# TensorE keep-awake matmuls at the end of the projection phase, and the order of gate, up and score matmuls in the attention phase

A Trainium2 kernel in raw Bass, reviewed for correctness before it was run.

## The reference

~~~python
import numpy as np
import jax
import jax.numpy as jnp
def _softmax(x, axis=-1):
    return jax.nn.softmax(x, axis=axis)
def _gelu(x):
    return jax.nn.gelu(x, approximate=True)
def _silu(x):
    return jax.nn.silu(x)
def _sigmoid(x):
    return jax.nn.sigmoid(x)
def _layernorm(x, axis=-1, eps=1e-05):
    m = jnp.mean(x, axis=axis, keepdims=True)
    v = jnp.var(x, axis=axis, keepdims=True)
    return (x - m) / jnp.sqrt(v + eps)
def _scatter_add(tgt, idx, src, axis=0):
    return tgt.at[idx].add(src)
def _segment_sum(src, seg, n):
    return jax.ops.segment_sum(src, seg, n)
kernel_name = 'mk_recurrent_d2_jaxref_r8_56ee85'
def setup_inputs(seed: int=0):
    np.random.seed(seed)
    _w = jnp.asarray
    def _L0_attn_setup():
        import jax, jax.numpy as jnp
        import numpy as np
        import math
        N_HEAD = 8
        N_EMBD = 128
        HEAD_DIM = N_EMBD // N_HEAD // 2
        LAYER_IDX = 4
        LAMBDA_INIT = 0.8 - 0.6 * math.exp(-0.3 * LAYER_IDX)
        RMS_EPS = float(jnp.finfo(jnp.float32).eps)
        LN_EPS = 1e-05
        def rmsnorm(x):
            return x * jax.lax.rsqrt(jnp.mean(x * x, axis=-1, keepdims=True) + RMS_EPS)
        def layernorm(x):
            mu = jnp.mean(x, axis=-1, keepdims=True)
            var = jnp.mean(jnp.square(x - mu), axis=-1, keepdims=True)
            return (x - mu) * jax.lax.rsqrt(var + LN_EPS)
        def rope_tables(T, dim, dtype):
            inv_freq = 1.0 / 10000.0 ** (np.arange(0, dim, 2, dtype=np.float32) / dim)
            t = np.arange(T, dtype=np.float32)
            freqs = np.outer(t, inv_freq)
            return (jnp.asarray(np.cos(freqs), dtype), jnp.asarray(np.sin(freqs), dtype))
        def apply_rotary(x, cos, sin):
            d = x.shape[-1] // 2
            x1, x2 = (x[..., :d], x[..., d:])
            c = cos[None, :, None, :]
            s = sin[None, :, None, :]
            return jnp.concatenate([x1 * c + x2 * s, -x1 * s + x2 * c], axis=-1)
        key = jax.random.key(seed)
        ks = jax.random.split(key, 9)
        B, T, C = (4, 256, N_EMBD)
        scale = 1.0 / math.sqrt(C)
        return {'x': jax.random.normal(ks[0], (B, T, C), jnp.float32), 'Wq': jax.random.normal(ks[1], (C, C), jnp.float32) * scale, 'Wk': jax.random.normal(ks[2], (C, C), jnp.float32) * scale, 'Wv': jax.random.normal(ks[3], (C, C), jnp.float32) * scale, 'Wproj': jax.random.normal(ks[4], (C, C), jnp.float32) * scale, 'lq1': jax.random.normal(ks[5], (HEAD_DIM,), jnp.float32) * 0.1, 'lk1': jax.random.normal(ks[6], (HEAD_DIM,), jnp.float32) * 0.1, 'lq2': jax.random.normal(ks[7], (HEAD_DIM,), jnp.float32) * 0.1, 'lk2': jax.random.normal(ks[8], (HEAD_DIM,), jnp.float32) * 0.1}
    _L0_attn_in = _L0_attn_setup()
    def _L0_ffn_setup():
        import jax, jax.numpy as jnp
        import numpy as np
        BLOCK = 16
        _GRID = jnp.array([0.0, 0.5, 1.0, 1.5, 2.0, 3.0, 4.0, 6.0], dtype=jnp.float32)
        _MID = jnp.array([0.25, 0.75, 1.25, 1.75, 2.5, 3.5, 5.0], dtype=jnp.float32)
        def fp4_quant_dequant(x):
            shape = x.shape
            xb = x.reshape(shape[:-1] + (shape[-1] // BLOCK, BLOCK))
            scale = jnp.max(jnp.abs(xb), axis=-1, keepdims=True) / 6.0
            scale = jnp.maximum(scale, jnp.float32(1e-12))
            xn = xb / scale
            idx = jnp.searchsorted(_MID, jnp.abs(xn))
            q = _GRID[idx] * jnp.sign(xn) * scale
            return q.reshape(shape)
        def fp4_linear(x, w):
            xq = fp4_quant_dequant(x)
            wq = fp4_quant_dequant(w)
            return jnp.einsum('bsk,nk->bsn', xq, wq)
        key = jax.random.key(seed)
        k1, k2, k3, k4 = jax.random.split(key, 4)
        H, I = (128, 352)
        x = jax.random.normal(k1, (4, 512, H), dtype=jnp.float32)
        w_gate = jax.random.normal(k2, (I, H), dtype=jnp.float32) * 0.02
        w_up = jax.random.normal(k3, (I, H), dtype=jnp.float32) * 0.02
        w_down = jax.random.normal(k4, (H, I), dtype=jnp.float32) * 0.02
        return {'x': x, 'w_gate': w_gate, 'w_up': w_up, 'w_down': w_down}
    _L0_ffn_in = _L0_ffn_setup()
    def _L1_attn_setup():
        import jax, jax.numpy as jnp
        import numpy as np
        NUM_HEADS = 16
        EPS = 1e-12
        def _l2norm(t):
            n = jnp.linalg.norm(t, axis=-1, keepdims=True)
            return t / jnp.maximum(n, EPS)
        key = jax.random.key(seed)
        ks = jax.random.split(key, 5)
        N, C, d = (16, 128, 128)
        x = jax.random.normal(ks[0], (N, C, d), dtype=jnp.float32)
        Wq = jax.random.normal(ks[1], (d, d), dtype=jnp.float32) * 0.02
        Wk = jax.random.normal(ks[2], (d, d), dtype=jnp.float32) * 0.02
        Wv = jax.random.normal(ks[3], (d, d), dtype=jnp.float32) * 0.02
        Wo = jax.random.normal(ks[4], (d, d), dtype=jnp.float32) * 0.02
        norm_const = 0.5 * jnp.ones((1, NUM_HEADS, 1, 1), dtype=jnp.float32)
        return {'x': x, 'Wq': Wq, 'Wk': Wk, 'Wv': Wv, 'Wo': Wo, 'norm_const': norm_const}
    _L1_attn_in = _L1_attn_setup()
    def _L1_ffn_setup():
        import jax, jax.numpy as jnp
        import numpy as np
        TOP_K = 2
        key = jax.random.key(seed)
        k0, k1, k2, k3, k4 = jax.random.split(key, 5)
        B, S, H, I, E = (1, 512, 128, 256, 8)
        hidden_states = jax.random.normal(k0, (B, S, H), dtype=jnp.float32)
        wg = jax.random.normal(k1, (E, H), dtype=jnp.float32) * 0.02
        w1 = jax.random.normal(k2, (E, I, H), dtype=jnp.float32) * 0.02
        w3 = jax.random.normal(k3, (E, I, H), dtype=jnp.float32) * 0.02
        w2 = jax.random.normal(k4, (E, H, I), dtype=jnp.float32) * 0.02
        return {'hidden_states': hidden_states, 'wg': wg, 'w1': w1, 'w3': w3, 'w2': w2}
    _L1_ffn_in = _L1_ffn_setup()
    _d = {'L0_attn_x': _L0_attn_in['x'], 'L0_attn_Wq': _L0_attn_in['Wq'], 'L0_attn_Wk': _L0_attn_in['Wk'], 'L0_attn_Wv': _L0_attn_in['Wv'], 'L0_attn_Wproj': _L0_attn_in['Wproj'], 'L0_attn_lq1': _L0_attn_in['lq1'], 'L0_attn_lk1': _L0_attn_in['lk1'], 'L0_attn_lq2': _L0_attn_in['lq2'], 'L0_attn_lk2': _L0_attn_in['lk2'], 'L0_ffn_w_gate': _L0_ffn_in['w_gate'], 'L0_ffn_w_up': _L0_ffn_in['w_up'], 'L0_ffn_w_down': _L0_ffn_in['w_down'], 'L1_attn_Wq': _L1_attn_in['Wq'], 'L1_attn_Wk': _L1_attn_in['Wk'], 'L1_attn_Wv': _L1_attn_in['Wv'], 'L1_attn_Wo': _L1_attn_in['Wo'], 'L1_attn_norm_const': _L1_attn_in['norm_const'], 'L1_ffn_wg': _L1_ffn_in['wg'], 'L1_ffn_w1': _L1_ffn_in['w1'], 'L1_ffn_w3': _L1_ffn_in['w3'], 'L1_ffn_w2': _L1_ffn_in['w2']}
    _x0 = _d['L0_attn_x']
    _d['L0_attn_x'] = jax.random.normal(jax.random.fold_in(jax.random.key(seed), 1), (4, 1024, 128), dtype=_x0.dtype)
    del _x0
    return _d
def reference(L0_attn_x, L0_attn_Wq, L0_attn_Wk, L0_attn_Wv, L0_attn_Wproj, L0_attn_lq1, L0_attn_lk1, L0_attn_lq2, L0_attn_lk2, L0_ffn_w_gate, L0_ffn_w_up, L0_ffn_w_down, L1_attn_Wq, L1_attn_Wk, L1_attn_Wv, L1_attn_Wo, L1_attn_norm_const, L1_ffn_wg, L1_ffn_w1, L1_ffn_w3, L1_ffn_w2):
    def _L0_attn_ref(x, Wq, Wk, Wv, Wproj, lq1, lk1, lq2, lk2):
        import jax, jax.numpy as jnp
        import numpy as np
        import math
        N_HEAD = 8
        N_EMBD = 128
        HEAD_DIM = N_EMBD // N_HEAD // 2
        LAYER_IDX = 4
        LAMBDA_INIT = 0.8 - 0.6 * math.exp(-0.3 * LAYER_IDX)
        RMS_EPS = float(jnp.finfo(jnp.float32).eps)
        LN_EPS = 1e-05
        def rmsnorm(x):
            return x * jax.lax.rsqrt(jnp.mean(x * x, axis=-1, keepdims=True) + RMS_EPS)
        def layernorm(x):
            mu = jnp.mean(x, axis=-1, keepdims=True)
            var = jnp.mean(jnp.square(x - mu), axis=-1, keepdims=True)
            return (x - mu) * jax.lax.rsqrt(var + LN_EPS)
        def rope_tables(T, dim, dtype):
            inv_freq = 1.0 / 10000.0 ** (np.arange(0, dim, 2, dtype=np.float32) / dim)
            t = np.arange(T, dtype=np.float32)
            freqs = np.outer(t, inv_freq)
            return (jnp.asarray(np.cos(freqs), dtype), jnp.asarray(np.sin(freqs), dtype))
        def apply_rotary(x, cos, sin):
            d = x.shape[-1] // 2
            x1, x2 = (x[..., :d], x[..., d:])
            c = cos[None, :, None, :]
            s = sin[None, :, None, :]
            return jnp.concatenate([x1 * c + x2 * s, -x1 * s + x2 * c], axis=-1)
        B, T, C = x.shape
        H, hd = (N_HEAD, HEAD_DIM)
        q = (x @ Wq.T).reshape(B, T, 2 * H, hd)
        k = (x @ Wk.T).reshape(B, T, 2 * H, hd)
        v = (x @ Wv.T).reshape(B, T, H, 2 * hd)
        cos, sin = rope_tables(T, hd, x.dtype)
        q = apply_rotary(rmsnorm(q), cos, sin)
        k = apply_rotary(rmsnorm(k), cos, sin)
        q = jnp.transpose(q, (0, 2, 1, 3)) * (1.0 / math.sqrt(hd))
        k = jnp.transpose(k, (0, 2, 1, 3))
        v = jnp.transpose(v, (0, 2, 1, 3))
        scores = jnp.einsum('bhqd,bhkd->bhqk', q, k)
        causal = jnp.tril(jnp.ones((T, T), bool))
        scores = jnp.where(causal[None, None], scores, -jnp.inf)
        attn = jax.nn.softmax(scores.astype(jnp.float32), axis=-1).astype(scores.dtype)
        attn = attn.reshape(B, H, 2, T, T)
        lam1 = jnp.exp(jnp.sum(lq1 * lk1))
        lam2 = jnp.exp(jnp.sum(lq2 * lk2))
        lam = lam1 - lam2 + LAMBDA_INIT
        attn = attn[:, :, 0] - lam * attn[:, :, 1]
        out = jnp.einsum('bhqk,bhkd->bhqd', attn, v)
        out = layernorm(out) * (1.0 - LAMBDA_INIT)
        out = jnp.transpose(out, (0, 2, 1, 3)).reshape(B, T, C)
        return out @ Wproj.T
    def _L0_ffn_ref(x, w_gate, w_up, w_down):
        import jax, jax.numpy as jnp
        import numpy as np
        BLOCK = 16
        _GRID = jnp.array([0.0, 0.5, 1.0, 1.5, 2.0, 3.0, 4.0, 6.0], dtype=jnp.float32)
        _MID = jnp.array([0.25, 0.75, 1.25, 1.75, 2.5, 3.5, 5.0], dtype=jnp.float32)
        def fp4_quant_dequant(x):
            shape = x.shape
            xb = x.reshape(shape[:-1] + (shape[-1] // BLOCK, BLOCK))
            scale = jnp.max(jnp.abs(xb), axis=-1, keepdims=True) / 6.0
            scale = jnp.maximum(scale, jnp.float32(1e-12))
            xn = xb / scale
            idx = jnp.searchsorted(_MID, jnp.abs(xn))
            q = _GRID[idx] * jnp.sign(xn) * scale
            return q.reshape(shape)
        def fp4_linear(x, w):
            xq = fp4_quant_dequant(x)
            wq = fp4_quant_dequant(w)
            return jnp.einsum('bsk,nk->bsn', xq, wq)
        gate = fp4_linear(x, w_gate)
        y = fp4_linear(x, w_up)
        h = jax.nn.silu(gate) * y
        return fp4_linear(h, w_down)
    def _L1_attn_ref(x, Wq, Wk, Wv, Wo, norm_const):
        import jax, jax.numpy as jnp
        import numpy as np
        NUM_HEADS = 16
        EPS = 1e-12
        def _l2norm(t):
            n = jnp.linalg.norm(t, axis=-1, keepdims=True)
            return t / jnp.maximum(n, EPS)
        N, C, d = x.shape
        H = NUM_HEADS
        hd = d // H
        def proj(W):
            return (x @ W.T).reshape(N, C, H, hd).transpose(0, 2, 1, 3)
        q = _l2norm(proj(Wq))
        k = _l2norm(proj(Wk))
        v = proj(Wv)
        v = v / jnp.power(jnp.float32(C), jax.nn.sigmoid(norm_const))
        kv = jnp.einsum('nhcd,nhce->nhde', k, v)
        attn = jnp.einsum('nhcd,nhde->nhce', q, kv)
        out = attn.transpose(0, 2, 1, 3).reshape(N, C, d)
        return out @ Wo.T
    def _L1_ffn_ref(hidden_states, wg, w1, w3, w2):
        import jax, jax.numpy as jnp
        import numpy as np
        TOP_K = 2
        orig_shape = hidden_states.shape
        H = orig_shape[-1]
        E = wg.shape[0]
        x = hidden_states.reshape(-1, H)
        router_logits = x @ wg.T
        probs = jax.nn.softmax(router_logits, axis=-1)
        topk_w, topk_idx = jax.lax.top_k(probs, TOP_K)
        topk_w = topk_w / jnp.sum(topk_w, axis=-1, keepdims=True)
        expert_w = jnp.sum(jax.nn.one_hot(topk_idx, E, dtype=x.dtype) * topk_w[..., None], axis=1)
        h1 = jnp.einsum('th,eih->tei', x, w1)
        h3 = jnp.einsum('th,eih->tei', x, w3)
        y = jnp.einsum('tei,ehi->teh', jax.nn.silu(h1) * h3, w2)
        out = jnp.einsum('te,teh->th', expert_w, y)
        return out.reshape(orig_shape)
    x = L0_attn_x
    xn = _layernorm(x, axis=-1)
    s = _L0_attn_ref(xn, L0_attn_Wq, L0_attn_Wk, L0_attn_Wv, L0_attn_Wproj, L0_attn_lq1, L0_attn_lk1, L0_attn_lq2, L0_attn_lk2)
    g = _silu(_L0_ffn_ref(xn, L0_ffn_w_gate, L0_ffn_w_up, L0_ffn_w_down))
    x = x + s * g
    xn = _layernorm(x, axis=-1)
    s = _L1_attn_ref(xn, L1_attn_Wq, L1_attn_Wk, L1_attn_Wv, L1_attn_Wo, L1_attn_norm_const)
    g = _silu(_L1_ffn_ref(xn, L1_ffn_wg, L1_ffn_w1, L1_ffn_w3, L1_ffn_w2))
    x = x + s * g
    return x
_drawn_inputs = setup_inputs
def setup_inputs(seed=0):
    import zlib
    import numpy as np
    out = dict(_drawn_inputs(seed))
    spreads = {'L1_attn_norm_const': (0.5, 0.6)}
    factors = {'L0_attn_Wq': 8.0,
     'L0_attn_Wk': 8.0,
     'L0_attn_Wv': 8.0,
     'L0_attn_Wproj': 8.0,
     'L0_attn_lq1': 8.0,
     'L0_attn_lk1': 8.0,
     'L0_attn_lq2': 8.0,
     'L0_attn_lk2': 8.0,
     'L0_ffn_w_gate': 8.0,
     'L0_ffn_w_up': 8.0,
     'L0_ffn_w_down': 8.0,
     'L1_attn_Wq': 8.0,
     'L1_attn_Wk': 8.0,
     'L1_attn_Wv': 8.0,
     'L1_attn_Wo': 8.0,
     'L1_ffn_wg': 8.0,
     'L1_ffn_w1': 8.0,
     'L1_ffn_w3': 8.0,
     'L1_ffn_w2': 8.0}
    for name, (base, spread) in spreads.items():
        noise = np.random.default_rng([zlib.crc32(name.encode()), seed]).standard_normal(out[name].shape)
        drawn = base * np.exp(spread * noise) if base else spread * noise
        out[name] = jnp.asarray(drawn.astype(out[name].dtype))
    for name, factor in factors.items():
        out[name] = (out[name] * factor).astype(out[name].dtype)
    return out
~~~

## The kernel before

This version passed the check below.

Parts that the change does not touch are left out, as marked.

~~~python
import math
from contextlib import ExitStack, contextmanager
import numpy as np
import concourse.bass as bass
from concourse import mybir
F32 = mybir.dt.float32
F16 = mybir.dt.float16
U32 = mybir.dt.uint32
ALU = mybir.AluOpType
ACT = mybir.ActivationFunctionType
AX = mybir.AxisListType
ds = bass.ds
P = 128
BATCH, T, C = 4, 1024, 128
TILES = BATCH * T // P
GT = 4
GROUPS = TILES // GT
GN = GT * P
HEADS0 = 8
SUB = 2 * HEADS0
HD = 8
QUADS = 4
PAIRS = QUADS // 2
RB = P // QUADS
KB = T // P
QC = 512
NQC = T // QC
INNER = 352
BLK = 16
ICH = [(0, 128), (128, 128), (256, 96)]
HEADS1 = 16
EXPERTS, EI = 8, 256
TB = T // P
FIRST, EARLIER = BATCH - 1, BATCH - 2
ROOM = BATCH * TB
PLACES = EXPERTS * (ROOM + 1)
SEEN = (FIRST * 2 * T + EXPERTS * (P - 1)) // P
ROW = C + 2
BODY = 6
TRIO = BODY // 2
BODIES = -(-((BATCH * 2 * T + EXPERTS * (P - 1)) // P) // BODY)
HELD = ((EARLIER * 2 * T - EXPERTS * (P - 1) + P - 1) // P) // BODY
WHOLE = ((FIRST * 2 * T - EXPERTS * (P - 1) + P - 1) // P) // TRIO
PARTS = 4
PARTS_OF = PARTS * EXPERTS
LISTS = (0, HELD * BODY, BODIES * BODY)
LIST = LISTS[2] - LISTS[1]
SOON = 5
BLANK = 11
SPARE = BODY * P
ROUND_MAGIC = 1.5 * 2.0 ** 23
LAMBDA_INIT = 0.8 - 0.6 * math.exp(-0.3 * 4)
RMS_EPS = float(np.finfo(np.float32).eps)
LN_EPS = 1e-5
# ... lines 55 to 68 left out
def phase(nc, label, carried=()):
    sems = list(carried)
    with ExitStack() as ctx:
        def sb(name, cols, dt=F32):
            return ctx.enter_context(nc.sbuf_tensor(f"{label}_{name}", [P, cols], dt))[:, :]
        def bank(name, banks=1, dt=F32):
            return ctx.enter_context(nc.psum_tensor(f"{label}_{name}", [P, banks * (512 if dt == F32 else 1024)], dt))[:, :]
        def sem(name):
            sems.append(nc.alloc_semaphore(name=f"{label}_{name}"))
# ... lines 78 to 85 left out
def project_phase(nc, io, m):
    with phase(nc, "project") as (sb, bank, sem), ExitStack() as ctx:
        HQK = 2 * SUB
# ... lines 89 to 137 left out
        def by_head(x):
            return x.rearrange("p (t n d) -> p t n d", t=GT, d=HD // 2)
        def run(eng, body, after=lambda u: None):
            def turn(u, odd, inner=False):
                body(*[(u + d, (odd + d) % 2) if inner or 0 <= u + d < GROUPS else None for d in (2, 1, 0, -1)])
            for u in range(-2, 1):
                turn(u, u % 2)
                after(u)
            with eng.Fori(0, GROUPS // 2 - 2) as it:
                turn(2 * it + 1, 1, True)
                turn(2 * it + 2, 0, True)
            for u in range(GROUPS - 3, GROUPS + 1):
                turn(u, u % 2)
                after(u)
        def qk_home(group, q):
            g, odd = group
            dst = m.qk[:, ds((g - odd) * (QUADS * T) + q * 2 * T, 2 * T)].rearrange("p (w n) -> p w n", w=2)
            return dst[:, :, odd * GN:(odd + 1) * GN], ps_turn[q % 2].rearrange("p (w n) -> p w n", w=2)
        LAST_GROUP = (GROUPS - 1, (GROUPS - 1) % 2)
        block = ctx.enter_context(nc.Block())
        @block.vector
        def _(dve):
            def body(a, b, c, d):
                if a:
                    statistics(a)
# ... lines 163 to 248 left out
            def keep_last(q):
                dve.wait_ge(qk_turned[q], GROUPS)
                dst, turned_qk = qk_home(LAST_GROUP, q)
                nc.vector.tensor_copy(dst, turned_qk).then_inc(qk_kept[q], 1)
            def small_factors():
# ... lines 254 to 260 left out
                nc.vector.tensor_reduce(lam_sum, lam_prod.rearrange("p (a d) -> p a d", d=HD), AX.X, ALU.add).then_inc(lam_step, 1)
            def after(u):
                if u == -2:
                    centre_values()
                    dve.wait_ge(ident_made, 1)
                    nc.vector.tensor_copy(m.ident16, m.ident).then_inc(ident_made, 1)
                if u == -1:
                    dve.wait_ge(fp4_in, 16 * 7)
                    round_weights(0, 3)
                if u == GROUPS - 1:
                    round_weights(5, FP4_PARTS)
                    small_factors()
                if u == GROUPS:
                    keep_last(1)
                    dve.wait_ge(w_turned, 2)
# ... lines 276 to 286 left out
            fp4_buf = fp4_amax, fp4_scale, fp4_inverse, fp4_power
            run(dve, body, after)
        @block.sync
        def _(sp):
# ... lines 291 to 301 left out
            sp.dma_start(m.norm_in, io["L1_attn_norm_const"].rearrange("a h b c -> (a h b c)").partition_broadcast(P)).then_inc(small_in, 16)
            with sp.Fori(0, GROUPS // 2) as it:
                for half in range(2):
                    sp.wait_ge(normed, 2 * it + half + 1)
                    sp.dma_start(m.xn[:, ds((2 * it + half) * GN, GN)], xn[half]).then_inc(xn_saved[half], 16)
            for half in range(2):
                sp.wait_ge(xn_saved[half], 16 * GROUPS // 2)
            sp.wait_ge(small_in, 16 * 5)
        @block.gpsimd
        def _(pool):
            def body(a, b, c, d):
                if c:
                    g, odd = c
# ... lines 315 to 337 left out
            nc.gpsimd.affine_select(out=heads, in_=heads, compare_op=ALU.is_ge, fill=0.0, base=HD - 1,
                                    pattern=[[HD, HEADS1], [0, HD]], channel_multiplier=-1)
            run(pool, body)
        @block.scalar
        def _(act):
# ... lines 343 to 346 left out
            def square(group, h):
# ... lines 348 to 353 left out
                nc.scalar.activation(dst[:, odd * GT + h * GT // 2:odd * GT + (h + 1) * GT // 2],
                                     qkv4[:, tiles, 2 * C:3 * C].rearrange("p t (w d) -> p t w d", d=C // PAIRS),
                                     ACT.Copy).then_inc(v_kept[h], 1)
            def body(a, b, c, d):
                if b:
                    square(b, 0)
# ... lines 360 to 397 left out
            act.dma_start(m.rope.rearrange("p (t k) -> p t k", k=HD),
                          io["rope"].rearrange("(t p) k -> p t k", p=P)).then_inc(rope_in, 16)
            def after(u):
                if u == GROUPS - 2:
                    act.wait_ge(small_in, 16 * 5)
                    nc.scalar.activation(norm_exp, m.norm_in, ACT.Exp, scale=-1.0).then_inc(norm_raised, 1)
            act.wait_ge(eps_made, 1)
            nc.scalar.activation(warm, m.eps_ln, ACT.Sqrt)
            run(act, body, after)
        @block.tensor
        def _(pe):
            def stay_awake(n):
                for _ in range(n):
                    nc.tensor.matmul(ps_w[:, 0:P], m.ident, m.ident, start=True, stop=True)
            def turn_quads(group, quads):
                g, odd = group
                for q in quads:
                    if q >= 2:
                        pe.wait_ge(qk_kept[q - 2], g + 1)
                    else:
                        once(pe, qk_kept[q + 2], g)
                    for w in range(2):
                        for j in range(GT):
                            src = parts[odd][w][:, j * SUB * RB + q * P:j * SUB * RB + (q + 1) * P]
                            ins = nc.tensor.transpose(ps_turn[q % 2][:, w * GN + j * P:w * GN + (j + 1) * P], src, m.ident16)
                    ins.then_inc(qk_turned[q], 1)
            def body(a, b, c, d):
                if b:
                    g, odd = b
                    if isinstance(g, int) and g == 0:
                        pe.wait_ge(v_centred, 1)
                    pe.wait_ge(xt_kept, g + 1)
                    for h in range(2):
                        once(pe, half_turned[h], g)
                        once(pe, v_kept[h], g)
                        for j in range(h * GT // 2, (h + 1) * GT // 2):
                            ins = nc.tensor.matmul(qkv4[:, j, 0:3 * C], xn_t[odd][:, j * P:(j + 1) * P],
                                                   m.att_w[:, 0:3 * C], start=True, stop=True)
                        ins.then_inc(qkv_made[h], 1)
                if d:
                    g, odd = d
                    if isinstance(g, int) and g == 0:
                        pe.wait_ge(ident_made, 2)
                    pe.wait_ge(low_doubled, g + 1)
                    turn_quads(d, range(2))
                    if c:
                        stay_awake(6)
                        turn_quads(d, range(2, QUADS))
                if a:
                    g, odd = a
                    if not d:
                        stay_awake(12)
                    pe.wait_ge(normed, g + 1)
                    once(pe, xt_kept, g)
                    for j in range(GT):
                        ins = nc.tensor.transpose(ps_xt[:, j * P:(j + 1) * P], xn[odd][:, j * P:(j + 1) * P], m.ident)
                    ins.then_inc(x_turned, 1)
                if d and not c:
                    pe.wait_ge(fp4_step[7], 1)
                    turn_weights(0)
                    turn_weights(1)
                    turn_quads(d, range(2, QUADS))
                    pe.wait_ge(w_kept[0], 1)
                    turn_weights(2)
            def turn_weights(j):
                at = 0
                for src, rows, cols in jobs[j]:
                    ins = nc.tensor.transpose(ps_of[j][0:cols, at:at + rows], src, m.ident[0:rows, 0:rows])
                    at += rows
                ins.then_inc(w_turned, 1)
            pe.wait_ge(ident_made, 1)
            run(pe, body)
def chunk_units():
    units = []
    for qc in range(NQC):
        def seg(j, at=0):
            off = max(0, j * P - qc * QC)
            return j, off, at, QC - off
        first = qc * QC // P
        units += [(qc, [seg(j)]) for j in range(first + 1)]
        units += [(qc, [seg(first + 1), seg(first + 3, QC - P)]), (qc, [seg(first + 2)])]
    return units
UNITS = chunk_units()
NU = len(UNITS)
LAST = [max(u for u, unit in enumerate(UNITS) if unit[0] == qc) for qc in range(NQC)]
FP4_PARTS = 7
def fp4_part(nc, dve, part, src, buf, out, floor, steps, count):
    amax, scale, inverse, power = buf
    blocks = src.rearrange("p (b k) -> p b k", k=BLK)
    outb = out.rearrange("p (b k) -> p b k", k=BLK)
    if part == 0:
        return nc.vector.tensor_reduce(amax, blocks, AX.X, ALU.max, apply_absolute_value=True).then_inc(steps[0], 1)
    dve.wait_ge(steps[part - 1], count)
    if part == 1:
        nc.vector.tensor_scalar(scale, amax, -1.0 / 6.0, -floor, ALU.mult, ALU.min).then_inc(steps[6], 1)
        dve.wait_ge(steps[6], count)
        return nc.vector.reciprocal(inverse, scale).then_inc(steps[1], 1)
    if part == 2:
        return nc.vector.scalar_tensor_tensor(out=outb, in0=blocks, scalar=-FP4_SHRINK, in1=bcast(inverse, 2, BLK),
                                              op0=ALU.mult, op1=ALU.mult).then_inc(steps[2], 1)
    if part == 3:
        return nc.vector.scalar_tensor_tensor(out=power, in0=out, scalar=FP4_SLOPE, in1=out, op0=ALU.mult,
                                              op1=ALU.mult).then_inc(steps[3], 1)
    if part == 4:
        return nc.vector.scalar_tensor_tensor(out=out, in0=power, scalar=FP4_BASE, in1=out, op0=ALU.add,
                                              op1=ALU.add).then_inc(steps[4], 1)
    if part == 5:
        return nc.vector.scalar_tensor_tensor(out=out, in0=power, scalar=FP4_BASE, in1=out, op0=ALU.add,
                                              op1=ALU.subtract).then_inc(steps[5], 1)
    return nc.vector.tensor_tensor(outb, outb, bcast(scale, 2, BLK), ALU.mult)
HEAD_SCALE = 1.0 / (2 * HD * (1.0 - LAMBDA_INIT) ** 2)
def normalise_heads(eng, m, u, rec, y):
    n = T // RB
    by_pair = y.rearrange("p (c w d) -> p c w d", w=PAIRS, d=2 * HD)
    for w in range(PAIRS):
        heads = m.ao[:, u * T + w * n * 2 * HD:u * T + (w + 1) * n * 2 * HD].rearrange("p (c d) -> p c d", d=2 * HD)
        ins = eng.tensor_tensor(by_pair[:, :, w], heads, bcast(rec[:, w * n:(w + 1) * n], 2, 2 * HD), ALU.mult)
    return ins
def attention_phase(nc, io, m):
    with phase(nc, "attend") as (sb, bank, sem), ExitStack() as ctx:
        ITER = BATCH * QUADS // 2
        STEPS = 2 * NU
        TICKS = 4 * STEPS
        LATE = TICKS + 49
        FIRST_REC = TICKS + 12
        LAG = 3
        PROBS = 10
        qk_slot = [sb(f"qk_slot{i}", 2 * T, F16) for i in range(2)]
        v_slot = [sb(f"v_slot{i}", KB * QUADS * RB) for i in range(2)]
        prob = [sb(f"prob{i}", 2 * QC) for i in range(PROBS)]
        NOB = QC // RB
        o_t = [sb(f"o_t{i}", QC) for i in range(NQC)]
        rden, o_scaled = sb("rden", NOB), [sb(f"o_scaled{i}", NOB * 2 * HD) for i in range(NQC)]
        xq, xq_t = sb("xq", GN), sb("xq_t", GN)
        x_buf = [sb(f"xq_{n}", GN // BLK) for n in ("amax", "scale", "inverse")] + [sb("xq_power", GN)]
        th, h, hq = sb("gate_tanh", INNER), sb("hidden", INNER), sb("hq", INNER)
        h_buf = [sb(f"hq_{n}", INNER // BLK) for n in ("amax", "scale", "inverse")] + [sb("hq_power", INNER)]
        hq_t = sb("hq_t", 3 * P)
        ty = sb("down_tanh", P)
        AO, NH = 2 * KB * RB, 2 * KB * RB // (2 * HD)
        head_sq = sb("head_square", AO)
        first_dev, first_rec, first_y = sb("first_dev", 2 * NH), sb("first_rec", 2 * NH), v_slot[0]
# ... lines 540 to 562 left out
        GATE, HIDDEN, DOWN, CHUNK = 3, 7, 9, 11
        PERIOD = STEPS // GT
        ORDER = [("x", 0)]
        for k in range(STEPS):
            if k % PERIOD == GATE:
                ORDER.append(("gate", k // PERIOD))
            ORDER += [("scores", k, 0), ("scores", k, 1)]
        PLACE = {use: i for i, use in enumerate(ORDER)}
# ... lines 571 to 574 left out
        def at_tile(n, step, tick):
            i, rest = divmod(n - 4 * step - tick, 4 * PERIOD)
            return i if rest == 0 and 0 <= i < GT else None
        def run(eng, place):
            def body(it, first=False):
                for n in range(TICKS):
                    place(it, n)
                    if not first and n + TICKS <= LATE:
                        place(it - 1, n + TICKS)
            body(0, True)
            with eng.Fori(1, ITER - 1) as it:
                body(it)
            body(ITER - 1)
            for n in range(TICKS, LATE + 1):
                place(ITER - 1, n)
# ... lines 590 to 665 left out
        def _(act):
# ... lines 667 to 682 left out
            def place(it, n):
# ... lines 684 to 689 left out
                if (i := at_tile(n, DOWN + 1, 0)) is not None:
                    act.wait_ge(down_made, 4 * it + i + 1)
                    nc.scalar.activation(ty, ps_f[:, 0:P], ACT.Tanh, scale=0.25).then_inc(ty_made, 1)
                    if isinstance(it, int) and it == ITER - 1 and i >= GT - 2:
                        first_heads_dev(i - (GT - 2))
            run(act, place)
        @block.vector
        def _(dve):
# ... lines 698 to 784 left out
            nc.vector.tensor_tensor(mask, mask, bcast(m.norm_div, 2, HD), ALU.mult)
            run(dve, place)
        @block.tensor
        def _(pe):
# ... lines 789 to 807 left out
            def turn_first(tiles, count):
# ... lines 809 to 811 left out
                ins.then_inc(x_turned, 1)
            def stay_awake(n):
                for _ in range(n):
                    nc.tensor.matmul(ps_o[:, 0:P], m.ident, m.ident, start=True, stop=True)
            def scores(it, k, pair):
                slot, u = divmod(k, NU)
                qc, segs = UNITS[u]
                first = isinstance(it, int) and it == 0
                qk = m.qk[:, slot * 2 * T:(slot + 1) * 2 * T] if first else qk_slot[slot]
                if u == 0:
                    once(pe, qk_staged[slot], 16 * it)
                wait_free(it, "scores", k, pair)
                dst = buffer("scores", k, pair)
                for j, off, at, cols in segs:
                    for s in range(2):
                        rows = slice(RB * (2 * pair + s), RB * (2 * pair + s + 1))
                        ins = nc.tensor.matmul(dst[:, s * QC + at:s * QC + at + cols], qk[rows, T + j * P:T + (j + 1) * P],
                                               qk[rows, qc * QC + off:(qc + 1) * QC], start=True, stop=True)
                ins.then_inc(s_made[u][pair], 1)
            def values(it, k):
                slot, u = divmod(k, NU)
                qc, segs = UNITS[u]
                if u == 0:
                    pe.wait_ge(v_staged[slot], it + 1)
                if segs[0][0] == 0:
                    if qc >= 1:
                        pe.wait_ge(o_kept[qc - 1], 2 * it + slot + 1)
                    else:
                        once(pe, o_kept[NQC - 1], 2 * it + slot)
                if segs[0][0] * P >= qc * QC:
                    pe.wait_ge(masked[u], 2 * (2 * it + slot + 1))
                else:
                    pe.wait_ge(exp_made[u][1], 2 * it + slot + 1)
                for j, off, at, cols in segs:
                    for s in range(QUADS):
                        ins = nc.tensor.matmul(ps_o[RB * s:RB * (s + 1), off:QC], v4[slot][:, j, s],
                                               probs(k, s // 2)[:, s % 2, at:at + cols],
                                               start=j == 0, stop=u in LAST and (j, off, at, cols) == segs[-1])
                ins.then_inc(pv_made[u], 1)
            def gate(it, i):
                first = isinstance(it, int) and it == 0
                pe.wait_ge(xt_kept, 1 if first and i == 0 else it + 2)
                wait_free(it, "gate", i)
                nc.tensor.matmul(buffer("gate", i)[:, 0:INNER], xq_t[:, i * P:(i + 1) * P], m.gu_w[:, 0:INNER], start=True,
                                 stop=True).then_inc(gate_made, 1)
            def up(it, i):
                nc.tensor.matmul(buffer("gate", i)[:, QC:QC + INNER], xq_t[:, i * P:(i + 1) * P], m.gu_w[:, INNER:2 * INNER],
                                 start=True, stop=True).then_inc(up_made, 1)
            def turn_hidden(it, i):
                if isinstance(it, int) and it == 0 and i == 0:
                    pe.wait_ge(xt_kept, 2)
                pe.wait_ge(hq_made, 4 * it + i + 1)
                once(pe, g_made, 4 * it + i)
                for c, (s, r) in enumerate(ICH):
                    ins = nc.tensor.transpose(ps_f[0:r, c * P:(c + 1) * P], hq[:, s:s + r], m.ident)
                ins.then_inc(h_turned, 1)
            def down(it, i):
                pe.wait_ge(h_kept, 4 * it + i + 1)
                for c, (s, r) in enumerate(ICH):
                    ins = nc.tensor.matmul(ps_f[:, 0:P], hq_t[0:r, c * P:(c + 1) * P], m.down_w[0:r, c * P:(c + 1) * P],
                                           start=c == 0, stop=c == 2)
                ins.then_inc(down_made, 1)
            def place(it, n):
                k, tick = divmod(n, 4)
                first = isinstance(it, int) and it == 0
                if k < STEPS:
                    alone = k % PERIOD == GATE
                    if n == 0 and not first:
                        turn_x(it)
                    if n == 6 and first:
                        stay_awake(6)
                        turn_first(range(1), 1)
                    if n == 10 and first:
                        stay_awake(6)
                    if n == 23 and first:
                        turn_first(range(1, GT), 2)
                    if tick == 0:
                        if alone:
                            gate(it, k // PERIOD)
                        scores(it, k, 0)
                        if alone:
                            up(it, k // PERIOD)
                        scores(it, k, 1)
                if tick == 2 and 0 <= k - LAG < STEPS:
                    values(it, k - LAG)
                if (i := at_tile(n, HIDDEN, 3)) is not None:
                    turn_hidden(it, i)
                if (i := at_tile(n, DOWN, 3)) is not None:
                    down(it, i)
            run(pe, place)
            pe.wait_ge(exp_made[NU - 1][1], 2 * ITER)
            pe.wait_ge(h_made, 4 * ITER)
            for _ in range(14):
                nc.tensor.matmul(ring[0][:, 0:P], m.ident, m.ident, start=True, stop=True)
ROUTE_STEPS = 15
WORD_STEPS = 7
SQUARE = 32
LIST_STEPS = 8
def load_tile(sp, m, s, t):
    return copy_tile(sp, m, s, sp.value_load(m.tile_place[0:1, ds(t, 1)], min_val=0, max_val=PLACES - 1))
def copy_tile(sp, m, s, place):
    src = m.slots.rearrange("(n p) c -> n p c", p=P)[ds(place, 1)].rearrange("a p c -> (a p) c")
    return sp.dma_start(m.x_pairs[s // TRIO][:, s % TRIO * ROW:(s % TRIO + 1) * ROW], src)
def scatter_rows(pool, m, rows, scattered):
    for t, c in rows:
        u, j = divmod(t, TB)
        pool.indirect_dma_start(m.slots, bass.IndirectOffsetOnAxis(m.slot_index[u][c][:, j:j + 1], 0),
                                m.rows[c][:, t * ROW:(t + 1) * ROW], None).then_inc(scattered, 16)
def linear_stage(nc, io, m, sb, bank, sem):
    HT = 2
    QKV = TB // HT
    NH = TB * HEADS0
    hdev, hrstd = sb("head_dev", BATCH * NH), sb("head_rstd", BATCH * NH)
    y, y_t = [sb(f"head_normed{u}", T) for u in range(1, BATCH)], m.y_t
    prod = sb("gated", T)
    stats, moments, sdev, rstd, shift, pad = (sb(n, c) for n, c in (
        ("stats", TB * 6), ("moments", TB * 2), ("sdev", TB), ("rstd", TB), ("shift", TB), ("pad", 1)))
    xt = sb("xn1_turned", T)
    qk_sq = sb("qk_square", HT * 2 * C)
    qk = sb("qk1", TB * 2 * C)
    v, q_t = sb("v1", T), sb("q1_turned", T)
    nsum, nroot, nrec = (sb(n, HT * 2 * HEADS1) for n in ("norm_sum", "norm_root", "norm_rec"))
    kv, kvo = sb("kv_masked", P), sb("kv_out", P)
    warm = sb("tanh_loaded", 1)
    LG = TB * EXPERTS
    order, logit, rest = (sb(n, LG) for n in ("expert_order", "logits", "logits_rest"))
    hot1, hot2, place = (sb(n, LG) for n in ("first_hot", "second_hot", "place"))
    hot = sb("hot", LG + EXPERTS, F16)
    top1, top2, code = sb("top1", TB), sb("top2", TB), sb("code", TB)
    before, earlier = sb("tokens_before", P), sb("parts_before", PARTS_OF * PARTS_OF)
    before16, ones16 = sb("tokens_before16", P, F16), sb("ones16", P, F16)
    tile_no, tile_nof = sb("tile_number_int", LIST, U32), sb("tile_number", LIST)
    own_no, own_nof = sb("own_number_int", 2, U32), sb("own_number", 2)
    tile_sel, tile_exp = sb("tile_select", 2 * PARTS_OF), sb("tile_expert", BODIES * BODY)
    held = [sb(f"held{u}", EXPERTS) for u in range(EARLIER, BATCH + 1)]
    until = sb("tiles_until", EXPERTS + PARTS_OF)
    code_in, code_row = sb("code_column", 2 * SQUARE), sb("code_row", 2 * SQUARE)
    start, reached, first_base = (sb(n, EXPERTS) for n in ("start_row", "reached", "first_base"))
    n_tiles, end, jump, step = (sb(n, PARTS_OF) for n in ("part_tiles", "part_end", "part_jump", "expert_step"))
    base = sb("part_base", PARTS_OF + 1)
    lead = [sb("lead", EXPERTS * EXPERTS), xt]
    tile_off = sb("tile_offset", LIST)
    digit, word, carry = sb("digit", BODIES * BODY), sb("body_word", BODIES), sb("carried_word", BODIES)
    after = sb("next_expert", BODIES, U32)
    slot1, slot2 = sb("slot1", TB), sb("slot2", TB)
    ps_f, ps_b, ps_c = bank("ps_f", 2), bank("ps_b", 2), bank("ps_c", 4)
    w_loaded, wg_loaded = sem("w_loaded"), sem("wg_loaded")
    hdev_made, hrstd_made, head_normed = (sem(n) for n in ("hdev_made", "hrstd_made", "head_normed"))
    y_turned, proj_made, gated, x1_made = (sem(n) for n in ("y_turned", "proj_made", "gated", "x1_made"))
    proj_half, half_gated, half_x1 = (sem(n) for n in ("proj_half", "half_gated", "half_x1"))
    stat_made, mom_made, sdev_made, rstd_made, shift_made = (sem(n) for n in (
        "stat_made", "mom_made", "sdev_made", "rstd_made", "shift_made"))
# ... lines 964 to 980 left out
    SHARE = 2
# ... lines 982 to 989 left out
    lead_of = lambda c: m.rows[c].rearrange("p (t c) -> p t c", c=ROW)[:, :, C + 1]
    def run(eng, turn):
        for u in range(BATCH):
            turn(u, heads=u + 2 < BATCH, tokens=u + 1 < BATCH, result=u >= 1)
# ... lines 994 to 1007 left out
    def vector(dve):
# ... lines 1009 to 1133 left out
        def lead_parts(g):
            S = PARTS if g else 1
            V, B = S * EXPERTS, min(S + 1, PARTS) * EXPERTS
# ... lines 1137 to 1143 left out
        def end_parts(g):
            V = PARTS_OF if g else EXPERTS
            nc.vector.tensor_tensor(jump[:, 0:V], jump[:, 0:V], n_tiles[:, 0:V], ALU.subtract)
            next(nc.vector.tensor_reduce(end[:, 0:V], square(lead[g], V), AX.X, ALU.add), g, 4)
        def code_tiles(g):
            V = PARTS_OF if g else EXPERTS
# ... lines 1150 to 1185 left out
        def spell_bodies(g):
# ... lines 1187 to 1191 left out
            nc.vector.tensor_copy(m.body_experts[:, lo:hi], word[:, lo:hi])
            word_step(nc.vector.tensor_copy(after[:, last:hi - 1], by_body[:, last + 1:hi, 0]), g, 5)
            word_step(nc.vector.tensor_scalar(after[:, last:hi - 1], after[:, last:hi - 1], 3 * (BODY + 2), None,
                                              ALU.logical_shift_left), g, 6)
            nc.vector.tensor_tensor(m.body_experts[:, last:hi - 1], m.body_experts[:, last:hi - 1], after[:, last:hi - 1],
                                    ALU.bitwise_or).then_inc(words_made, 1)
        def list_rest(b, s):
# ... lines 1199 to 1244 left out
        def turn(u, heads=True, tokens=True, result=True):
# ... lines 1246 to 1278 left out
            if heads:
                turn_heads(u + 2)
        run(dve, turn)
        spell_bodies(0)
        mask_kv(FIRST)
        return list_rest
    def gpsimd(pool):
# ... lines 1286 to 1317 left out
        pool.wait_ge(row_marked, 2)
        run(pool, turn)
        pool.wait_ge(row_copied, 16 * BATCH)
        pool.wait_ge(index_made, BATCH)
    def scalar(act):
# ... lines 1323 to 1382 left out
        def last(what):
# ... lines 1384 to 1387 left out
            if what == "kept":
                keep_s(FIRST)
        run(act, turn)
        nc.scalar.activation(warm, m.eps_ln, ACT.Silu)
        return last
    def tensor(pe):
        def stay_awake(n):
            for _ in range(n):
                nc.tensor.matmul(ps_f[:, 512:512 + P], m.ident, m.ident, start=True, stop=True)
# ... lines 1397 to 1405 left out
        def turn_x(u):
            for h in range(2):
                if u >= 1:
                    pe.wait_ge(gated, u + 1)
                    stay_awake(5 if h == 0 else 1)
                pe.wait_ge(normed[h], u + 1)
                if h == 1:
# ... lines 1413 to 1447 left out
        def multiply_kv(u, part):
            if part == QKV - 2 and u + 1 < BATCH:
                pe.wait_ge(gated, u + 2)
                stay_awake(6)
            pe.wait_ge(qk_normed[part], u + 1)
            pe.wait_ge(v_kept[part], u + 1)
# ... lines 1454 to 1479 left out
        def turn(u, heads=True, tokens=True, result=True):
# ... lines 1481 to 1494 left out
            if tokens:
                project_qkv(u + 1, 0)
                stay_awake(2)
                multiply_kvo(u)
                stay_awake(3)
                turn_q(u)
        def last(what):
# ... lines 1502 to 1505 left out
            if what == "attended":
                attend(FIRST)
        run(pe, turn)
        return last
    stage = Memory()
# ... lines 1511 to 1517 left out
def expert_stage(nc, io, out, m, L, sb, bank, sem):
    SB, APART = BODY, 2
    TT = 4
    HANDS, LINE = TILES // TT, 4
    AMID = 2
    EARLY = HELD - 1
# ... lines 1524 to 1559 left out
    def experts(eng, b):
# ... lines 1561 to 1566 left out
        return expert
    def run(eng, pairs, rest, apart=1, listed=HELD - 1, known=lambda: None):
        pairs(0, first=True)
        for b in range(1, apart):
            pairs(b)
# ... lines 1572 to 1585 left out
    def sync(sp):
# ... lines 1587 to 1601 left out
        OLD = SEEN // BODY
# ... lines 1603 to 1661 left out
    def vector(dve, list_rest):
# ... lines 1663 to 1688 left out
        def finish(k):
# ... lines 1690 to 1692 left out
            nc.vector.tensor_tensor(res[k], res[k], tokens(m.x, k), ALU.add).then_inc(res_made[k], 1)
        def pairs(b, first=False, end=False, part=None):
            for s in range(SB):
                if s % TRIO == 0:
# ... lines 1697 to 1702 left out
                if s >= 2:
                    keep_y(b, s - 2)
                elif not first:
                    keep_y(b - 1, SB + s - 2)
                if (k := hand_at(part, s, 4)) is not None:
# ... lines 1708 to 1717 left out
        dve.wait_ge(spare_made, 1)
        run(dve, pairs, rest, apart=APART)
    def scalar(act, last):
        def keep_x(b, s):
# ... lines 1722 to 1731 left out
        def gate(k):
            act.wait_ge(summed[k % LINE], k // LINE + 1)
            nc.scalar.activation(ty[k % LINE], y_sum[k % LINE], ACT.Silu, scale=0.5).then_inc(ty_made[k % LINE], 1)
        def pairs(b, first=False, end=False, part=None):
            expert = experts(act, b)
            for s in range(SB):
# ... lines 1738 to 1747 left out
                elif not end:
                    if s + 3 == SB:
                        ahead = experts(act, b + 1)
                    keep_w(b + 1, s + 3 - SB, ahead(s + 5 - SB))
                if first and s == 0:
                    last("turned")
                if first and s == 1:
                    last("kept")
                if (k := hand_at(part, s, 5)) is not None:
# ... lines 1757 to 1763 left out
        act.wait_ge(L.words_made, WORD_STEPS)
        first = experts(act, 0)
        keep_w(0, 0, first(2))
        last("multiplied")
        for s in range(1, 3):
            keep_w(0, s, first(s + 2))
        run(act, pairs, rest, listed=HELD - 2, known=lambda: act.wait_ge(L.words_made, 2 * WORD_STEPS))
    def tensor(pe, last):
        def turn_x(b, s):
# ... lines 1773 to 1775 left out
            nc.tensor.transpose(ps_x[s % 2][:, 0:P], x_tile(s), m.ident).then_inc(x_turned[s], 1)
        def up(b, s):
            pe.wait_ge(xt_kept, nth(b, s))
            pe.wait_ge(w_kept, nth(b, s))
# ... lines 1780 to 1784 left out
        def down(b, s, expert):
# ... lines 1786 to 1790 left out
            ins.then_inc(y_made, 1)
        def pairs(b, first=False, end=False, part=None):
            expert = experts(pe, b)
            for s in range(SB):
                if s >= 1:
                    up(b, s)
                if s + 2 < SB:
                    turn_x(b, s + 2)
                elif not end:
                    turn_x(b + 1, s + 2 - SB)
                if first and s == 0:
                    last("turned")
                if first and s == 1:
                    last("attended")
                if first and s == 3:
                    pe.wait_ge(L.s_kept, BATCH)
                if s >= 2:
                    down(b, s - 2, expert(s))
                elif not first:
                    down(b - 1, SB + s - 2, expert(s))
            if not end:
                up(b + 1, 0)
        def rest(b):
            expert = experts(pe, b)
# ... lines 1815 to 1818 left out
        last("multiplied")
        up(0, 0)
        pe.wait_ge(L.w_loaded, 32)
        pe.wait_ge(L.words_made, WORD_STEPS)
        run(pe, pairs, rest, known=lambda: pe.wait_ge(L.words_made, 2 * WORD_STEPS))
    stage = Memory()
    stage.sync, stage.vector, stage.gpsimd, stage.scalar, stage.tensor = sync, vector, gpsimd, scalar, tensor
    stage.prepare = prepare
    return stage
def routed_phase(nc, io, out, m):
    with phase(nc, "routed") as (sb, bank, sem), ExitStack() as ctx:
        def named(make, stage):
            return lambda name, *rest: make(f"{stage}_{name}", *rest)
        L = linear_stage(nc, io, m, *(named(f, "linear") for f in (sb, bank, sem)))
        E = expert_stage(nc, io, out, m, L, *(named(f, "expert") for f in (sb, bank, sem)))
# ... lines 1834 to 1855 left out
def build(nc, io, out):
    with ExitStack() as ctx:
        def sb(name, cols, dt=F32, ctx=ctx):
            return ctx.enter_context(nc.sbuf_tensor(name, [P, cols], dt))[:, :]
        m = Memory()
        m.slots = nc.dram_tensor("slots", (PLACES * P, ROW), F32, kind="Internal").ap()
        m.outputs = nc.dram_tensor("expert_outputs", (SPARE + 2 * BATCH * T, C), F32, kind="Internal").ap()
# ... lines 1863 to 1887 left out
_INS = ["L0_attn_x", "L0_attn_Wq", "L0_attn_Wk", "L0_attn_Wv", "L0_attn_Wproj", "L0_attn_lq1", "L0_attn_lk1",
        "L0_attn_lq2", "L0_attn_lk2", "L0_ffn_w_gate", "L0_ffn_w_up", "L0_ffn_w_down", "L1_attn_Wq", "L1_attn_Wk",
        "L1_attn_Wv", "L1_attn_Wo", "L1_attn_norm_const", "L1_ffn_wg", "L1_ffn_w1", "L1_ffn_w3", "L1_ffn_w2"]
_LAID = ["L0_attn_Wq", "L0_attn_Wk", "L0_attn_Wv", "L0_attn_Wproj", "L1_attn_Wq", "L1_attn_Wk", "L1_attn_Wv", "L1_attn_Wo",
# ... lines 1892 to 1896 left out
def laid_out(given):
# ... lines 1898 to 1900 left out
    att = [*subs, given["L0_attn_Wv"].T, proj, *(given[n].T for n in ("L1_attn_Wq", "L1_attn_Wk", "L1_attn_Wv", "L1_attn_Wo"))]
    up = np.concatenate([given["L1_ffn_w1"], given["L1_ffn_w3"]], axis=1)
    down = given["L1_ffn_w2"].reshape(EXPERTS, C, EI // P, P)
    return {"att_w_laid": np.concatenate(att, axis=1), "w13_laid": up.transpose(2, 0, 1).reshape(C, EXPERTS * 2 * EI),
            "w2_laid": down.transpose(3, 0, 2, 1).reshape(P, EXPERTS * EI), "wg_laid": given["L1_ffn_wg"].T}
def kernel(**inputs):
# ... lines 1907 to 1917 left out
    for name, a in arrays.items():
        io[name] = nc.dram_tensor(name, a.shape, F32, kind="ExternalInput").ap()
    out = nc.dram_tensor("out", (BATCH, T, C), F32, kind="ExternalOutput").ap()
# ... lines 1921 to 1923 left out
~~~

## The change

The change aims to keep the PE array at its full clock across the hand-over from the projection phase to the attention phase. It adds dummy identity matmuls after the next-to-last pipeline turn and after the last one, and drops a later burst in attention that these should make unnecessary. In the attention loop the `up` matmul now follows `gate` directly, ahead of both score pairs, so that the gated hidden values can start sooner.

~~~diff
--- before.py
+++ after.py
@@ -464,10 +464,14 @@
                 for src, rows, cols in jobs[j]:
                     ins = nc.tensor.transpose(ps_of[j][0:cols, at:at + rows], src, m.ident[0:rows, 0:rows])
                     at += rows
                 ins.then_inc(w_turned, 1)
+            def after(u):
+                if u == GROUPS - 1:
+                    stay_awake(18)
             pe.wait_ge(ident_made, 1)
-            run(pe, body)
+            run(pe, body, after)
+            stay_awake(4)
 def chunk_units():
     units = []
     for qc in range(NQC):
         def seg(j, at=0):
@@ -880,18 +884,15 @@
                         turn_x(it)
                     if n == 6 and first:
                         stay_awake(6)
                         turn_first(range(1), 1)
-                    if n == 10 and first:
-                        stay_awake(6)
                     if n == 23 and first:
                         turn_first(range(1, GT), 2)
                     if tick == 0:
                         if alone:
                             gate(it, k // PERIOD)
+                            up(it, k // PERIOD)
                         scores(it, k, 0)
-                        if alone:
-                            up(it, k // PERIOD)
                         scores(it, k, 1)
                 if tick == 2 and 0 <= k - LAG < STEPS:
                     values(it, k - LAG)
                 if (i := at_tile(n, HIDDEN, 3)) is not None:
~~~

## The check

The check is the build for the chip, then a run in the instruction-level simulator with its race detector on. The run must end, and the outputs must be finite and agree with the reference within bounds. The ways it can end:

A. it passes
B. a data race: two accesses to the same memory (SBUF, PSUM or DRAM) that nothing orders, a PSUM bank conflict among them
C. a semaphore race: a wait that different increments can meet, or an increment or clear that is not ordered with a wait and can change what the wait sees
D. deadlock or hang: instructions wait on each other for ever, whether the build finds the cycle, the simulator stops, or the run times out
E. NaN or inf turns up in an output or on the way
F. wrong values: finite, but they differ from the reference by more than the check allows
G. a read of memory that was never written or still holds another tile's data, or an access out of bounds
H. the build refuses the kernel: no space, an operand or instruction that the hardware rules do not allow, or a check of the builder such as low-precision accumulation
I. the chip stops the program with an error

## The review, before the run

**Attention: `up` before `scores(it, k, 0)`.** `up` has no wait of its own and relies on `wait_free(it, "gate", i)` inside `gate`.
- With NU = 10, STEPS = 20 and PERIOD = 5, `ORDER` has 1 + 4 + 40 = 45 entries.
- With ps_o and ps_f holding one bank each, the ring would be three two-bank buffers. The previous owner of a gate buffer is then always `scores(k-2, 1)`.
- `scores(k, 0)` frees a different buffer, last owned by `scores(k-1, 0)`. The old position of `up` therefore gained nothing from that wait.
- One exp per pair drains both halves, so gate's wait covers columns `QC:QC+INNER` too.
- ScalarE may read the gate half while `up` writes the other half. Those are different banks, and this was already so before.
- `up_made` still rises once per tile. Nothing visible uses it to mean that score pair 0 is done. Safe.

**Attention: burst at `n == 10` removed.** It carried no semaphore. `values` first writes ps_o at n = 14, with `start=j == 0` over all 512 columns. Safe.

**Projection: which turns the hook reaches.** GROUPS = 8. `run` calls `after` for u = -2..0 and 5..8, so `if u == GROUPS - 1` fires once, at u = 7. `turn_weights` sits under `if d and not c`, which holds only at u = 8. The 18 matmuls therefore come before any weight transpose. They write `ps_w[:, 0:P]` exactly as the existing `stay_awake(6)` does. A later transpose into that bank follows in PE order. Safe.

**Projection: `stay_awake(4)` after `run`.** This place deserves the least trust. At u = 8 the last steps that the PE issues are, in order:
- `turn_weights(0)` and `turn_weights(1)`
- quads 2 and 3
- `pe.wait_ge(w_kept[0], 1)`
- `turn_weights(2)`

The four matmuls into `ps_w[:, 0:P]` now come straight after, with no wait between.

The question is whether `ps_w` is one of the `ps_of` banks, whose definition is not shown. The bank count points that way. `qkv4` needs four banks, `ps_turn` two and `ps_xt` one, so `ps_w` is the eighth and last. Three weight jobs need places, and job 2 waits for `w_kept[0]`, so `ps_of[2]` reuses `ps_of[0]`. A spare bank would have made that wait needless. `ps_w` and `ps_xt` are the natural pair, and every earlier `stay_awake` ran before the weight turns.

- If `ps_w` is `ps_of[0]` and `ps_of[2]`, job 2's transposes increment `w_turned` to 3 and a reader starts copying. At the same time the PE writes identity products over the first 128 columns. No semaphore reports job 2's copy back to the PE.
- If `ps_w` is `ps_of[1]`, VectorE reads it after `dve.wait_ge(w_turned, 2)`. The PE holds only `w_kept[0]`, which names job 0. Its earlier `qk_kept[1]` wait is met by `keep_last(1)`, which precedes that read. Still unordered, unless `w_kept[0]` is raised after job 1's copy.

The Trainium skill (PSUM — Partial Sum Buffer) says that a TensorE write and another engine's read on one bank and quadrant at once is an error rather than a stall. A race detector needs only the missing order. If the write won, the transposed weights would hold an identity block and the values would be wrong, but the race should be reported first. By contrast, the closing burst in attention waits on `exp_made` and `h_made` before it touches `ring[0]`.

**Other points.** No semaphore increment or wait is added, and `up`, which has no wait of its own, only moves earlier, so no count changes and no new cycle can form. `m.ident` is made before `run` (`pe.wait_ge(ident_made, 1)`). Shapes are 128×128 fp32, as in the existing bursts. The dummy output is finite. The one innocent reading is that `ps_w` is pure scratch, outside `ps_of`.

Chances: A 19%, B 70%, C 2%, D 2%, E 1%, F 3%, G 1%, H 1%, I 1%.

Forecast: B

## The result

The version failed with a data race.

~~~text
PsumBankConflict: PSUM bank conflict (core 0): DVE READ(project_ps_w) and the earlier PE WRITE(project_ps_w) both use PSUM bank 7, partitions 0-31, and nothing orders them: the earlier instruction is PE instruction #429 and engine DVE is only synchronized with PE instructions through #425. Two engines may not access one 2048-byte PSUM bank within the same 32-partition quadrant at the same time, reads included and whether or not their bytes overlap (here partitions 0-127 on PE and 0-127 on DVE): the bank is one single-ported RAM per partition and the hardware does not arbitrate. On trn2 the NEFF runs to completion and NRT reports TRAINIUM_NC_ERROR_TYPE_PSUM_COLLISION (NRT_EXEC_COMPLETED_WITH_ERR, code 1004), a colliding read can return corrupted data and a colliding Activation or DVE write is mostly dropped; measured for every pairing of a PE write, an Activation read or write and a DVE read or write in one block, clean across quadrants and across banks. Order the two with a semaphore wait, or put them on different banks. (neuron-cc's scheduler fences such pairs, in a pass concourse does not run; Tile serializes the accesses to each PSUM bank.)
Prior Instruction I-1248 :  PE Matmult out=[dt.float32@project_ps_w_set:[[512, 128], [1, 128]]] in=[dt.float32@ident_set:[[128, 128], [1, 128]], dt.float32@ident_set:[[128, 128], [1, 128]]] start_tensor_calc=True stop_tensor_calc=True tile_size=(128, 128) tile_position=(0, 0) 
Current Instruction I-431 : DVE TensorCopy wait:S[project_w_turned]>=3 out=[dt.float32@down_w_set:[[384, 128], [1, 128]]] in=[dt.float32@project_ps_w_set:[[512, 128], [1, 128]]] 
Prior Instruction Traceback:
  File
~~~

## The repair

A later version passed the same check. Against the failing version:

~~~diff
--- before.py
+++ after.py
@@ -464,19 +464,20 @@
                 for src, rows, cols in jobs[j]:
                     ins = nc.tensor.transpose(ps_of[j][0:cols, at:at + rows], src, m.ident[0:rows, 0:rows])
                     at += rows
                 ins.then_inc(w_turned, 1)
             def after(u):
                 if u == GROUPS - 1:
                     stay_awake(18)
             pe.wait_ge(ident_made, 1)
             run(pe, body, after)
-            stay_awake(4)
+            for _ in range(4):
+                nc.tensor.matmul(ps_qkv[:, 0:P], m.ident, m.ident, start=True, stop=True)
 def chunk_units():
     units = []
     for qc in range(NQC):
         def seg(j, at=0):
             off = max(0, j * P - qc * QC)
             return j, off, at, QC - off
         first = qc * QC // P
         units += [(qc, [seg(j)]) for j in range(first + 1)]
         units += [(qc, [seg(first + 1), seg(first + 3, QC - P)]), (qc, [seg(first + 2)])]
~~~

## Why

**The lines.** The closing `stay_awake(4)` after `run(pe, body, after)` is the cause. `stay_awake` writes `ps_w[:, 0:P]`. The last turn is u = GROUPS = 8, where `d` is group 7 and `c` is None, so the branch `if d and not c` runs. Its last steps on the PE are, in code order:

- `pe.wait_ge(w_kept[0], 1)`
- `turn_weights(2)`, which ends with `ins.then_inc(w_turned, 1)`, the third increment
- the four dummy matmuls, with no wait between

**The message.** The reader is a DVE `TensorCopy` that waits for `project_w_turned>=3`, reads 128 columns of `project_ps_w` and writes `down_w_set`. That wait orders the copy after the transposes of job 2 and after nothing later on the PE.

The tool puts the known point at PE instruction #425 and the conflicting write at #429. The write is a matmul of `ident_set` by `ident_set` into 128 columns of `project_ps_w`. The gap of four fits #425 as job 2's last transpose and #426 to #429 as the four dummies, the fourth being the one named. Both accesses use bank 7 on partitions 0-127. The dummies do not wait for the copy, and the copy does not wait for the dummies.

The wait for three also indicates that job 2's result lies in `ps_w`, so that `ps_of[2]` is in that bank. The definitions of `ps_of` and `jobs` are not printed. `w_kept[0]` cannot help, because the PE waits for it before job 2 is turned.

**Why the older bursts were safe.** `stay_awake(12)` runs only where `a` is set and `d` is not, so at u = -2, -1 and 0. `stay_awake(6)` needs both `c` and `d`, so it runs at u = 1 to 7. All of these come before the first weight transpose at u = 8, and the PE's own order puts them before every `w_turned` increment.

**The repair.** Only one place differs. The four closing matmuls now write `ps_qkv[:, 0:P]` instead of `ps_w`. No PE instruction of this phase then writes `ps_w` after job 2, so the copy no longer shares the bank with a PE write. This removes the shared bank itself, so it is a cure and does not merely silence the check.

It needs the PE to be ordered after the last readers of that bank of `ps_qkv`. The visible code gives `pe.wait_ge(low_doubled, g + 1)` and the `qk_kept` waits for group 7. What orders the last value copy by ScalarE is not visible in full. The repaired version passed the race detector, which settles that point for the check.

**What has nothing to do with it.** The repaired version keeps these lines and passes:

- the `after` hook with `stay_awake(18)`, which runs once at u = 7
- `up` placed directly after `gate`
- the removed burst at `n == 10`

**What is not settled.** Which bank job 1 uses is not shown. Whether the simulator's copy would have read transposed weights or identity values is not shown either, since the run ended at the conflict. Keeping `ps_w` and making the PE wait for the last copy of job 2's result should also work (not run).

## On a chip

It can do harm on a chip: the Trainium skill (PSUM — Partial Sum Buffer) says a TensorE write and a VectorE read of one bank and quadrant at once are not arbitrated, end the run with status 1004 and mostly give the reader wrong data. Even without an overlap in time, a dummy matmul that lands before the copy replaces the first 128 columns of `ps_w` with identity products. That second point rests on the code; no chip run is shown.

## The review in hindsight

The review named the line and the bank before the run, and in its first case a reader that starts at the third `w_turned` increment, without naming its engine. Two steps decided it. The bank count made `ps_w` the eighth and last bank, which agrees with the tool's bank 7. The wait on `w_kept[0]` before `turn_weights(2)` was read as a sign that job 2 reuses a bank.

From these came the passage that the message bears out, as far as the missing order goes: "job 2's transposes increment `w_turned` to 3 and a reader starts copying. At the same time the PE writes identity products over the first 128 columns." The tool's `wait:S[project_w_turned]>=3` is that reader.

The review also split the new bursts correctly. It cleared the 18 matmuls at u = 7 because they come before any weight transpose, and it doubted only the four that come after. Its clearance of the attention changes is borne out by the repaired version, which keeps them. It left open which `ps_of` entry shares the bank and gave both cases; the message supports the first as far as `ps_of[2]` goes, and does not show where `ps_of[0]` lies. No real flaw stands out.

## What to carry to other kernels

A dummy matmul kept only to hold the clock is still a PSUM write, so it needs the same ordering as a real one. When such a burst is added at a new point, list every result still unread in its bank at that point, and look for a wait on the PE that the completion of each reader meets. A helper that was safe earlier in the phase may not be safe after the bank has been given a second use. Whichever bank the burst is aimed at, check that the PE has waited for the last access to that bank by each other engine.
